# A change to a kernel

A Trainium2 kernel in raw Bass. Each change is traced through the code before it is run; then its result is given, and at the end why.

## The inputs

From the reference program:

~~~python
kernel_name = 'mk_adaln_d1_jaxref_r8_2fb08e'
~~~

The reference program's inputs, by name, type and shape:

~~~text
L0_attn_x: float32 [8, 1024, 128]
L0_attn_enc_q: float32 [8, 128, 16]
L0_attn_enc_v: float32 [8, 128, 16]
L0_attn_metric_w1: float32 [128, 64]
L0_attn_metric_b1: float32 [64]
L0_attn_metric_w2: float32 [64, 128]
L0_attn_metric_b2: float32 [128]
L0_attn_base_metric: float32 [8, 16]
L0_attn_hebb_U: float32 [8, 16, 4]
L0_attn_hebb_V: float32 [8, 4, 16]
L0_attn_decoder: float32 [128, 128]
L0_ffn_Wr: float32 [8, 128]
L0_ffn_A: float32 [8, 64, 128]
L0_ffn_Bw: float32 [8, 128, 64]
L0_c: float32 [8, 128]
L0_wmod: float32 [128, 768]
~~~

## The kernel

This version passes the check below. Parts that the changes do not touch are left out, as marked.

~~~python
from contextlib import ExitStack
import numpy as np
import concourse.bass as bass
from concourse import mybir
ALU = mybir.AluOpType
ACT = mybir.ActivationFunctionType
F32 = mybir.dt.float32
BF16 = mybir.dt.bfloat16
AX_X = mybir.AxisListType.X
P = 128
NB, T, D = 8, 1024, 128
NH, HD = 8, 16
WIN, TOPK = 64, 32
RANK = 4
NE, ER = 8, 64
NR, NG = 4, 2
TP = T + WIN
CH = P
NCH = NB * T // CH
CPB = T // CH
HALF = 512
VD = HD + 1
SW = 3 * WIN + 2 * HD
BIG = 1e30
GONE = -1e4
EPS_LN = 1e-5
GATE2 = 0.2 * 0.2
C_ID = 0
C_MASK = C_ID + P
C_UNF = C_MASK + SW
C_ROW = C_UNF + 2 * WIN
C_SELN = C_ROW + 3
C_SELQ = C_SELN + NG * NH
C_SELE = C_SELQ + NR * HD
C_BLK = C_SELE + HD
C_EXP = C_BLK + NG * NR
C_END = C_EXP + NE * ER
def constants():
    c = np.zeros((P, C_END), np.float32)
    c[:, C_ID:C_ID + P] = np.eye(P, dtype=np.float32)
    i = (np.arange(P) % WIN)[:, None]
    late = (np.arange(P) >= WIN)[:, None]
    j = np.arange(WIN)[None, :]
    own = np.where(j > i, BIG, np.where(j == i, -BIG, 0.0))
    before = np.where(j > i, 0.0, BIG)
    none = np.zeros_like(own)
    first, middle, last = np.where(late, none, before), np.where(late, before, own), np.where(late, own, none)
    c[:, C_MASK:C_MASK + 3 * WIN] = np.concatenate([first, middle, last], 1)
    c[:, C_UNF:C_UNF + 2 * WIN] = np.concatenate([np.where(late, middle, first), np.where(late, last, middle)], 1) <= 0
    e = np.arange(P) % 32
    r = np.arange(P) // 32
    c[:, C_ROW] = np.where(e < HD, -2.0, 0.0)
    c[:, C_ROW + 1] = e == HD + 1
    c[:, C_ROW + 2] = (e == HD) | (e == HD + 1)
    for p in range(P):
        if e[p] < HD:
            for g in range(NG):
                c[p, C_SELN + g * NH + NG * r[p] + g] = -0.5
            c[p, C_SELQ + r[p] * HD + e[p]] = 1.0
            c[p, C_SELE + e[p]] = 1.0
    for h in range(NH):
        c[h * RANK:(h + 1) * RANK, C_BLK + (h % NG) * NR + h // NG] = 1.0
    for x in range(NE):
        c[x, C_EXP + x * ER:C_EXP + (x + 1) * ER] = 1.0
    return c
def adaln_block(nc, x, encq, encv, w1, b1, w2, b2, base, hebu, hebv, dec, wr, amat, bmat, cin, wmod, consts, out):
    ctx = ExitStack()
    def sb(name, shape, dt=F32):
        return ctx.enter_context(nc.sbuf_tensor(name, shape, dt))
    def sem(name):
        return ctx.enter_context(nc.semaphore(name))
    with ctx:
        con = sb("con", [P, C_END])
        encq_sb = sb("encq_sb", [P, NG, P])
        encv_sb = sb("encv_sb", [P, P])
        w1_sb = sb("w1_sb", [P, NG, 64])
        b1_sb = sb("b1_sb", [64, 1])
        w2_sb = sb("w2_sb", [64, NG, P])
        b2_sb = sb("b2_sb", [P, NG])
        base_sb = sb("base_sb", [P, NG])
        hebu_sb = sb("hebu_sb", [NH * RANK, HD])
        hebv_sb = sb("hebv_sb", [NH * RANK, HD])
        dec_sb = sb("dec_sb", [P, D])
        wr_sb = sb("wr_sb", [P, NE])
        a_sb = sb("a_sb", [P, 4, D])
        b_sb = sb("b_sb", [P, 4, D])
        c_sb = sb("c_sb", [P, NB])
        wmod_sb = sb("wmod_sb", [P, 6 * D])
        x0_sb = sb("x0_sb", [NB, D])
        ident = con[:, C_ID:C_ID + P]
        seln = con[:, C_SELN:C_SELN + NG * NH].rearrange("p (g h) -> p g h", g=NG)
        unf = con[:, C_UNF:C_UNF + 2 * WIN].rearrange("p (v j) -> p v j", v=2)
        ident_bf = sb("ident_bf", [P, P], BF16)
        mask_bf = sb("mask_bf", [P, SW], BF16)
        bias = sb("bias", [P, 4])
        hT_all = sb("hT_all", [P, NB * TP])
        qT_all = sb("qT_all", [P, NG, NB * TP])
        dec_b = sb("dec_b", [P, NB, D])
        g_b = sb("g_b", [P, NB, D])
        selheb = sb("selheb", [P, NG, 2, NR * HD])
        aS = sb("aS", [P, NG, NB])
        modT = sb("modT", [P, 6, NB])
        ec = sb("ec", [P, NB])
        sil = sb("sil", [P, NB])
        modn = sb("modn", [NB, 6 * D])
        gn = sb("gn", [NB, 2, D])
        gsgn = sb("gsgn", [NB, 2, D])
        gabs = sb("gabs", [NB, 2, D])
        udiag = sb("udiag", [NH * RANK, NG, NR, 32])
        vdiag = sb("vdiag", [NH * RANK, NG, NR, HD])
        key = sb("key", [P, 2, NH * WIN])
        big = sb("big", [P, 2, 2, NH * CH])
        xp = big[:, 0].rearrange("p s (u c d) -> p (s u) c d", u=2, c=4)
        xn = key[:].rearrange("p h (c d) -> p h c d", c=4)
        st_p = sb("st_p", [P, 4, 4, 6])
        mv_p = sb("mv_p", [P, 4, 4, 2])
        rs_p = sb("rs_p", [P, 4, 4])
        qsum = sb("qsum", [P, NG, 2, NB])
        qsum8 = sb("qsum8", [P, NG, NB])
        sig = sb("sig", [P, NG, NB])
        h1 = sb("h1", [64, NB])
        sp = sb("sp", [P, 8, NG * NB])
        z8 = sb("z8", [NB, 9, P])
        s8 = sb("s8", [NB, 24, 8])
        o0T = sb("o0T", [P, NB])
        h0T = sb("h0T", [P, NB])
        gateT = sb("gateT", [NE, NB])
        mI = sb("mI", [P, 4, D])
        gate_er = sb("gate_er", [P, 4, NB])
        bsc = big[:].rearrange("p a s (b d) -> p (a s) b d", b=NB)
        hst = sb("hst", [P, 2, 3 * WIN])
        tst = sb("tst", [P, 2, NG, CH])
        sst = sb("sst", [P, 2, NG, SW])
        sqs = sb("sqs", [P, 2, NG, 3 * WIN])
        nst = sb("nst", [NH, 2, 3 * WIN])
        work = sb("work", [P, 2, NH * WIN])
        m8 = sb("m8", [P, NH, 8])
        wun = big[:, 0].rearrange("p s (h j) -> p s h j", h=NH)
        wts = big[:, 1].rearrange("p s (h t) -> p s h t", h=NH)
        vst = sb("vst", [P, 4, NH, 2, VD])
        qh = sb("qh", [P, 4, NH, 2 * HD])
        cst = sb("cst", [P, 2, NH, VD])
        den = sb("den", [P, 2, NH])
        rden = sb("rden", [P, 2, NH])
        selm = sb("selm", [P, 2, NG, NH])
        n2 = sb("n2", [P, 4, NH])
        n2g = sb("n2g", [P, 4, NH])
        lnn = sb("lnn", [P, NH])
        rnn = sb("rnn", [P, 2, NH])
        gat = sb("gat", [P, 4, NH])
        hsc = sb("hsc", [P, NH])
        t1 = sb("t1", [P, NH * HD])
        t2 = sb("t2", [P, NH * HD])
        osp = sb("osp", [P, 2, NH * HD])
        oT = sb("oT", [P, 2, CH])
        xs = sb("xs", [P, 4, D])
        x2 = sb("x2", [P, 2, D])
        st_c = sb("st_c", [P, 6])
        mv_c = sb("mv_c", [P, 2, 2])
        lv_c = sb("lv_c", [P, 1])
        nm_c = sb("nm_c", [P, 1])
        nb_c = sb("nb_c", [P, 1])
        rs_c = sb("rs_c", [P, 2])
        n_c = sb("n_c", [P, 2, D])
        h2T = sb("h2T", [P, 2, CH])
        yo = sb("yo", [P, 2, D])
        psD = ctx.enter_context(nc.psum_tensor("psD", [P, 4, 512], F32))
        psW = ctx.enter_context(nc.psum_tensor("psW", [P, 2, 512], F32))
        psC = ctx.enter_context(nc.psum_tensor("psC", [P, 512], F32))
        psX = ctx.enter_context(nc.psum_tensor("psX", [P, 512], F32))
        pH = psD[:].rearrange("p r (g x) -> p (r g) x", g=NG)
        pQH = pH[:, :, 3 * WIN:SW]
        pV = psW[:, 1, 0:2 * P].rearrange("p (v x) -> p v x", v=2)
        pC = psC[:, 0:NH * 2 * VD]
        pO = psX[:, 2 * P:3 * P]
        pAtt = psX[:, 3 * P:4 * P]
        pN2 = psX[:, 0:P]
        pY = psX[:, P:2 * P]
        pN = psW[0:NH, 0, 0:3 * WIN]
        pNN = psW[:, 0, 3 * WIN:3 * WIN + NH]
        con_in = sem("con_in")
        c_in = sem("c_in")
        wq_in = sem("wq_in")
        wts_in = sem("wts_in")
        bias_set = sem("bias_set")
        bf_set = sem("bf_set")
        ec_ready = sem("ec_ready")
        sil_ready = sem("sil_ready")
        pmod_ready = sem("pmod_ready")
        modT_ready = sem("modT_ready")
        modn_ready = sem("modn_ready")
        dve_chain = sem("dve_chain")
        pool_chain = sem("pool_chain")
        gates_n_ready = sem("gates_n_ready")
        pgate_ready = sem("pgate_ready")
        gaw_ready = sem("gaw_ready")
        decb_ready = sem("decb_ready")
        diag_ready = sem("diag_ready")
        pheb_ready = sem("pheb_ready")
        selheb_ready = sem("selheb_ready")
        xp_in = [sem(f"xp_in{i}") for i in range(4)]
        mv_ready = sem("mv_ready")
        lnv_p = sem("lnv_p")
        rs_ready = sem("rs_ready")
        st_ready = sem("st_ready")
        xn_ready = sem("xn_ready")
        pT_ready = sem("pT_ready")
        hT_ready = sem("hT_ready")
        pq_ready = sem("pq_ready")
        q_ready = sem("q_ready")
        qsum8_ready = sem("qsum8_ready")
        pads_ready = sem("pads_ready")
        sig_ready = sem("sig_ready")
        pm1_ready = sem("pm1_ready")
        h1_ready = sem("h1_ready")
        pm2_ready = sem("pm2_ready")
        z_ready = sem("z_ready")
        sp_act = sem("sp_act")
        sp_dve = sem("sp_dve")
        aS_ready = sem("aS_ready")
        p0_ready = sem("p0_ready")
        r0_act = sem("r0_act")
        r0_dve = sem("r0_dve")
        r0_pe = sem("r0_pe")
        gb_free = sem("gb_free")
        bsc_ready = sem("bsc_ready")
        pG_ready = sem("pG_ready")
        gatew_ready = sem("gatew_ready")
        gb_ready = sem("gb_ready")
        ones_set = sem("ones_set")
        waits_alone = sem("waits_alone")
        opnd_ready = sem("opnd_ready")
        s_ready = sem("s_ready")
        pn_ready = sem("pn_ready")
        nst_ready = sem("nst_ready")
        rows_in = [sem("rows_in0"), sem("rows_in1")]
        dist_ready = sem("dist_ready")
        v_ready = sem("v_ready")
        outer_ready = sem("outer_ready")
        d2_ready = sem("d2_ready")
        ln_done = sem("ln_done")
        key_ready = sem("key_ready")
        vst_ready = sem("vst_ready")
        qhs_ready = sem("qhs_ready")
        picked = sem("picked")
        square_done = sem("square_done")
        wsel_ready = sem("wsel_ready")
        w_ready = sem("w_ready")
        wt_ready = sem("wt_ready")
        wts_ready = sem("wts_ready")
        c_ready = sem("c_ready")
        cst_ready = sem("cst_ready")
        den_done = sem("den_done")
        rden_ready = sem("rden_ready")
        nm_done = sem("nm_done")
        nb_done = sem("nb_done")
        rs_done = sem("rs_done")
        n2_ready = sem("n2_ready")
        n2g_ready = sem("n2g_ready")
        lnn_done = sem("lnn_done")
        rnn_ready = sem("rnn_ready")
        mix_step = sem("mix_step")
        osp_ready = sem("osp_ready")
        po_ready = sem("po_ready")
        oT_ready = sem("oT_ready")
        att_ready = sem("att_ready")
        xs_in = [sem(f"xs_in{i}") for i in range(4)]
        x2_ready = sem("x2_ready")
        stc_ready = sem("stc_ready")
        mvc_ready = sem("mvc_ready")
        lnc_done = sem("lnc_done")
        nc_ready = sem("nc_ready")
        pn2_ready = sem("pn2_ready")
        h2T_ready = sem("h2T_ready")
        y_ready = sem("y_ready")
        yo_ready = sem("yo_ready")
        out_in = [sem("out_in0"), sem("out_in1")]
        def need(eng, s, value):
            if isinstance(value, int) and value <= 0:
                return
            eng.wait_ge(s, value)
        def wait_alone(eng, s, value):
            if isinstance(value, int) and value <= 0:
                return
            eng.wait_ge(s, value)
            if not isinstance(value, int):
                eng.sem_inc(waits_alone, 1)
        ROWS_IN = 16 * (1 + NR + NG + NG)
        FIRST, LAST = -3, NCH + 2
        LOOP0, LOOP1, UNROLL = 5, 58, 4
        def steps(eng, step, routing=None):
            for i in range(FIRST, LOOP0):
                if routing and i <= 1:
                    routing(i)
                step(i, i % UNROLL)
            with eng.Fori(LOOP0, LOOP1, UNROLL) as i0:
                for u in range(UNROLL):
                    step(i0 + u, (LOOP0 + u) % UNROLL)
            for i in range(LOOP1 + UNROLL - 1, LAST + 1):
                step(i, i % UNROLL)
        def there(i, off):
            return not isinstance(i, int) or 0 <= i + off < NCH
        def column(k):
            return k * CH + (k // CPB) * WIN
        block = ctx.enter_context(nc.Block())
        @block.sync
        def _(sync):
            xh = x.rearrange("(n c p) d -> p n c d", c=4, p=P)
            for n in range(2):
                sync.dma_start(xp[:, n], xh[:, n]).then_inc(xp_in[n], 16)
            sync.dma_start(c_sb[:], cin).then_inc(c_in, 16)
            sync.dma_start(wmod_sb[:], wmod).then_inc(c_in, 16)
            sync.dma_start(con[:], consts).then_inc(con_in, 16)
            sync.dma_start(encq_sb[:], encq).then_inc(wq_in, 16)
            for n in range(2, 4):
                sync.dma_start(xp[:, n], xh[:, n]).then_inc(xp_in[n], 16)
            for dst, src in ((encv_sb, encv), (w1_sb, w1), (b1_sb, b1), (w2_sb, w2), (b2_sb, b2), (base_sb, base),
                             (hebu_sb, hebu), (hebv_sb, hebv), (dec_sb, dec), (wr_sb, wr), (a_sb, amat), (b_sb, bmat)):
                sync.dma_start(dst[:], src).then_inc(wts_in, 16)
            sync.dma_start(x0_sb[:], x.rearrange("(b t) d -> b t d", b=NB)[:, 0, :]).then_inc(wts_in, 16)
            with sync.Fori(4, 2 * NB - 3, 4) as n0:
                for u in range(4):
                    sync.wait_ge(xn_ready, n0 - 3 + u)
                    sync.dma_start(xp[:, u], xh[:, bass.ds(n0 + u, 1)].squeeze(1)).then_inc(xp_in[u], 16)
            xc = x.rearrange("(n p) d -> p n d", p=P)
            oc = out.rearrange("(n p) d -> p n d", p=P)
            def step(i, ph):
                k = i - 3
                if there(i, -3):
                    s = (ph - 3) % 2
                    sync.wait_ge(yo_ready, k + 1)
                    sync.dma_start(oc[:, bass.ds(k, 1)].squeeze(1), yo[:, s]).then_inc(out_in[s], 16)
                k, s = i + 3, (ph + 3) % 2
                if there(i, 3):
                    c0 = column(k)
                    need(sync, dist_ready, k - 1)
                    sync.dma_start(hst[:, s], hT_all[:, bass.ds(c0, 3 * WIN)]).then_inc(rows_in[s], 16)
                    for r in range(NR):
                        rows = slice(32 * r, 32 * r + HD + 1)
                        sync.dma_start(tst[rows, s], qT_all[rows, :, bass.ds(c0 + WIN, CH)]).then_inc(rows_in[s], 16)
                    sync.wait_ge(nst_ready, k + 1)
                    for g in range(NG):
                        sync.dma_start(sst[HD:P:32, s, g, 0:3 * WIN], nst[g:NH:NG, s]).then_inc(rows_in[s], 16)
                    for g in range(NG):
                        sync.dma_start(tst[HD + 1:P:32, s, g], nst[g:NH:NG, s, WIN:3 * WIN]).then_inc(rows_in[s], 16)
                k = i + 1
                if there(i, 1):
                    need(sync, att_ready, k - 3)
                    sync.dma_start(xs[:, (ph + 1) % 4], xc[:, bass.ds(k, 1)].squeeze(1)).then_inc(xs_in[(ph + 1) % 4], 16)
# ... lines 350 to 357 left out
        def _(pool):
            links = [0]
            def link(ins):
                links[0] += 1
                ins.then_inc(pool_chain, 1)
                pool.wait_ge(pool_chain, links[0])
# ... lines 364 to 366 left out
            for s in range(4):
                nc.gpsimd.memset(vst[:, s, :, :, HD:VD], 1.0).then_inc(ones_set, 1)
            pool.wait_ge(con_in, 16)
            nc.gpsimd.tensor_copy(sst[:, :, :, 3 * WIN:3 * WIN + HD].rearrange("p s g e -> p (s g) e"),
                                  con[:, C_SELE:C_SELE + HD].unsqueeze(1).broadcast_to([P, 2 * NG, HD])).then_inc(ones_set, 1)
            nc.gpsimd.tensor_copy(ident_bf[:], ident).then_inc(bf_set, 1)
            nc.gpsimd.tensor_copy(mask_bf[:], con[:, C_MASK:C_MASK + SW]).then_inc(bf_set, 1)
            pool.wait_ge(wts_in, 16 * 13)
            pool.wait_ge(ones_set, 1)
            hk = NH * RANK
            for g in range(NG):
                blk = con[0:hk, C_BLK + g * NR:C_BLK + (g + 1) * NR].unsqueeze(2).broadcast_to([hk, NR, HD])
                for dst, src in ((udiag[:, g, :, 0:HD], hebu_sb), (vdiag[:, g], hebv_sb)):
                    nc.gpsimd.tensor_tensor(dst, src[:].unsqueeze(1).broadcast_to([hk, NR, HD]), blk,
                                            ALU.mult).then_inc(diag_ready, 1)
            with pool.Fori(0, NB) as b:
                c0 = b * TP
                pool.wait_ge(hT_ready, 2 * b + 1)
                nc.gpsimd.tensor_copy(hT_all[:, bass.ds(c0, WIN)],
                                      hT_all[:, bass.ds(c0 + WIN, 1)].broadcast_to([P, WIN])).then_inc(pads_ready, 1)
                pool.wait_ge(q_ready, 4 * b + 2)
                nc.gpsimd.tensor_copy(qT_all[:, :, bass.ds(c0, WIN)],
                                      qT_all[:, :, bass.ds(c0 + WIN, 1)].broadcast_to([P, NG, WIN])).then_inc(pads_ready, 1)
            pool.wait_ge(pads_ready, 2 * NB)
            pool.wait_ge(q_ready, 4 * NB)
            def step(i, ph):
                k, s, s4 = i - 2, ph % 2, (ph - 2) % 4
                if there(i, -2):
                    q, hb = qh[:, s4, :, 0:HD], qh[:, s4, :, HD:2 * HD]
                    h3 = "p (h e) -> p h e"
                    pool.wait_ge(rnn_ready, k + 1)
                    nc.gpsimd.tensor_tensor(hsc[:], gat[:, s4], rnn[:, s], ALU.mult).then_inc(mix_step, 1)
                    pool.wait_ge(cst_ready, 2 * (k + 1))
                    nc.gpsimd.tensor_tensor(t1[:].rearrange(h3, h=NH), cst[:, s, :, 0:HD], q, ALU.mult).then_inc(mix_step, 1)
                    pool.wait_ge(mix_step, 5 * k + 1)
                    nc.gpsimd.tensor_tensor(t2[:].rearrange(h3, h=NH), hb, hsc[:].unsqueeze(2).broadcast_to([P, NH, HD]),
                                            ALU.mult).then_inc(mix_step, 1)
                    pool.wait_ge(mix_step, 5 * k + 3)
                    nc.gpsimd.tensor_tensor(t2[:].rearrange(h3, h=NH), t2[:].rearrange(h3, h=NH), q, ALU.mult).then_inc(mix_step, 1)
                    pool.wait_ge(rden_ready, k + 1)
                    nc.gpsimd.tensor_tensor(t1[:].rearrange(h3, h=NH), t1[:].rearrange(h3, h=NH),
                                            rden[:, s].unsqueeze(2).broadcast_to([P, NH, HD]), ALU.mult).then_inc(mix_step, 1)
                    need(pool, po_ready, k - 1)
                    pool.wait_ge(mix_step, 5 * k + 5)
                    nc.gpsimd.tensor_tensor(osp[:, s], t1[:], t2[:], ALU.add).then_inc(osp_ready, 1)
                k, s, s4 = i - 1, (ph - 1) % 2, (ph - 1) % 4
                if there(i, -1):
                    need(pool, wt_ready, 8 * (k - 1))
                    for w in range(2):
                        pool.wait_ge(wsel_ready, 2 * k + 1 + w)
                        heads = slice(4 * w, 4 * w + 4)
                        nc.gpsimd.tensor_tensor(
                            wun[:, s, heads].rearrange("p h (v j) -> p h v j", v=2),
                            work[:, s].rearrange("p (h j) -> p h j", h=NH)[:, heads].unsqueeze(2).broadcast_to([P, 4, 2, WIN]),
                            unf.unsqueeze(1).broadcast_to([P, 4, 2, WIN]), ALU.mult).then_inc(w_ready, 1)
                k, s = i + 3, (ph + 3) % 2
                if there(i, 3):
                    b, c0 = k // CPB, column(k)
                    win = qT_all[:, :, bass.ds(c0, 3 * WIN)]
                    wait_alone(pool, pn_ready, k - 1)
                    nc.gpsimd.tensor_tensor(sqs[:, s], win, win, ALU.mult).then_inc(opnd_ready, 1)
                    if isinstance(i, int) and i == FIRST:
                        pool.wait_ge(aS_ready, 1)
                    wait_alone(pool, dist_ready, k - 1)
                    nc.gpsimd.tensor_tensor(sst[:, s, :, 0:3 * WIN], qT_all[:, :, bass.ds(c0, 3 * WIN)],
                                            aS[:, :, bass.ds(b, 1)].broadcast_to([P, NG, 3 * WIN]), ALU.mult).then_inc(s_ready, 1)
                    nc.gpsimd.tensor_tensor(selm[:, s], seln, aS[:, :, bass.ds(b, 1)].broadcast_to([P, NG, NH]),
                                            ALU.mult).then_inc(opnd_ready, 1)
                k, s4 = i + 1, (ph + 1) % 4
                if there(i, 1):
                    wait_alone(pool, n2_ready, k + 1)
                    wait_alone(pool, rnn_ready, k - 3)
                    nc.gpsimd.tensor_scalar(gat[:, s4], n2[:, s4], GATE2, 0.1, ALU.is_gt, ALU.mult).then_inc(n2g_ready, 1)
                    nc.gpsimd.tensor_scalar(n2g[:, s4], n2[:, s4], 1e-18, None, ALU.max).then_inc(n2g_ready, 1)
            def routing(i):
                if i == 0:
                    pool.wait_ge(r0_dve, 10)
                    for kt in range(2, 4):
                        nc.gpsimd.tensor_tensor(bsc[:, kt], b_sb[:, kt].unsqueeze(1).broadcast_to([P, NB, D]),
                                                gate_er[:, kt].unsqueeze(2).broadcast_to([P, NB, D]), ALU.mult).then_inc(bsc_ready, 1)
                if i == 1:
                    pool.wait_ge(pG_ready, 2)
            steps(pool, step, routing)
        @block.scalar
        def _(act):
# ... lines 452 to 455 left out
            def logvar(n, u):
                act.wait_ge(mv_ready, 4 * n + 4)
                nc.scalar.activation(rs_p[:, u], mv_p[:, u, :, 1], ACT.Ln, bias=bias[:, 0:1]).then_inc(lnv_p, 1)
            def invstd(n, u):
                act.wait_ge(lnv_p, n + 1)
                nc.scalar.activation(rs_p[:, u], rs_p[:, u], ACT.Exp, scale=-0.5).then_inc(rs_ready, 1)
# ... lines 462 to 464 left out
            act.wait_ge(pmod_ready, 1)
            nc.scalar.activation(modT[:].rearrange("p j b -> p (j b)"), psC[:, 0:6 * NB], ACT.Copy).then_inc(modT_ready, 1)
            act.wait_ge(pmod_ready, 2)
            for j in range(2):
# ... lines 469 to 471 left out
            def columns(n):
                return bass.ds((n // 2) * TP + WIN + (n % 2) * HALF, HALF)
            def to_hT(n, u):
                b = n // 2
                act.wait_ge(pT_ready, n + 1)
                nc.scalar.activation(hT_all[:, columns(n)], psW[:, u % 2], ACT.Identity, bias=modT[:, 0, bass.ds(b, 1)],
                                     scale=modT[:, 1, bass.ds(b, 1)]).then_inc(hT_ready, 1)
            def to_q(n, u):
                for g in range(NG):
                    act.wait_ge(pq_ready, 2 * n + g + 1)
                    nc.scalar.activation(qT_all[:, g, columns(n)], psD[:, 2 * (u % 2) + g], ACT.Relu,
                                         bias=con[:, C_ROW + 2:C_ROW + 3],
                                         accum_out=qsum[:, g, u % 2, bass.ds(n // 2, 1)]).then_inc(q_ready, 1)
            to_hT(0, 0)
            act.wait_ge(pheb_ready, 2)
            for g in range(NG):
                nc.scalar.activation(selheb[:, g, 1], psX[:, 256 + g * 64:320 + g * 64], ACT.Copy).then_inc(selheb_ready, 1)
            for s in range(2):
                nc.scalar.activation(sst[:, s, :, 3 * WIN + HD:SW], psX[:, 384:384 + NG * HD].rearrange("p (g e) -> p g e", g=NG),
                                     ACT.Copy).then_inc(selheb_ready, 1)
            logvar(2, 2)
# ... lines 493 to 507 left out
            act.wait_ge(pm1_ready, 1)
            nc.scalar.activation(h1[:], psX[0:64, 0:NB], ACT.Gelu, bias=b1_sb[:]).then_inc(h1_ready, 1)
            act.wait_ge(p0_ready, 1)
            nc.scalar.activation(z8[:, 0:2].rearrange("p a b -> p (a b)"), psW[0:NB, 1, 0:256], ACT.Copy).then_inc(r0_act, 1)
# ... lines 512 to 523 left out
            def routing(i):
                if i == -2:
                    act.wait_ge(r0_dve, 4)
                    nc.scalar.activation(s8[:, 7, 0:1], s8[:, 6, 1:2], ACT.Ln, bias=bias[0:NB, 0:1]).then_inc(r0_act, 1)
                    act.wait_ge(r0_act, 5)
                    nc.scalar.activation(s8[:, 7, 1:2], s8[:, 7, 0:1], ACT.Exp, scale=-0.5).then_inc(r0_act, 1)
                    act.wait_ge(r0_dve, 7)
                    nc.scalar.activation(s8[:, 11], s8[:, 8], ACT.Exp, bias=s8[:, 10, 0:1]).then_inc(r0_act, 1)
            def step(i, ph):
                def weights(w):
                    if there(i, -1):
                        wk = work[:, (ph - 1) % 2, w * 4 * WIN:(w + 1) * 4 * WIN]
                        act.wait_ge(picked, 16 * (i - 1) + 15 + w)
                        nc.scalar.activation(wk, wk, ACT.Square).then_inc(square_done, 1)
                        act.wait_ge(square_done, 2 * (i - 1) + 1 + w)
                        nc.scalar.activation(wk, wk, ACT.Exp, scale=-1.0).then_inc(wsel_ready, 1)
# ... lines 540 to 563 left out
                def to_wts(w):
                    if there(i, -1):
                        act.wait_ge(wt_ready, 8 * (i - 1) + 4 * w + 4)
                        need(act, c_ready, i - 2)
                        nc.scalar.activation(wts[:, (ph - 1) % 2, 4 * w:4 * w + 4].rearrange("p h t -> p (h t)"), psW[:, w],
                                             ACT.Copy).then_inc(wts_ready, 1)
# ... lines 570 to 596 left out
                if there(i, -3):
                    act.wait_ge(y_ready, k + 1)
                    need(act, out_in[s], 16 * (k // 2))
                    nc.scalar.activation(yo[:, s], pY, ACT.Copy).then_inc(yo_ready, 1)
                k, s, s4 = i - 1, (ph - 1) % 2, (ph - 1) % 4
                if there(i, -1):
# ... lines 603 to 628 left out
        def _(dve):
            links = [0]
            def link(ins):
                links[0] += 1
                ins.then_inc(dve_chain, 1)
                dve.wait_ge(dve_chain, links[0])
            v = nc.vector
            def stats(n, u):
                dve.wait_ge(xp_in[u], 16 * (n // 4) + 16)
                for c in range(4):
                    v.bn_stats(st_p[:, u, c], xp[:, u, c]).then_inc(st_ready, 1)
                for c in range(4):
                    wait_alone(dve, st_ready, 4 * n + c + 1)
                    v.bn_aggr(mv_p[:, u, c], st_p[:, u, c]).then_inc(mv_ready, 1)
            def normalise(n, u):
                dve.wait_ge(rs_ready, n + 1)
                need(dve, pT_ready, n - 1)
                for c in range(4):
                    last = v.tensor_scalar(xn[:, u % 2, c], xp[:, u, c], mv_p[:, u, c, 0:1],
                                           rs_p[:, u, c:c + 1], ALU.subtract, ALU.mult)
                last.then_inc(xn_ready, 1)
            def every_8th(b):
                dve.wait_ge(q_ready, 4 * b + 4)
                v.tensor_reduce(qsum8[:, :, bass.ds(b, 1)], qT_all[:, :, bass.ds(b * TP + WIN, T // 8, step=8)],
                                AX_X, ALU.add).then_inc(qsum8_ready, 1)
# ... lines 654 to 676 left out
            for g in range(NG):
                v.tensor_copy(selheb[:, g, 0], con[:, C_SELQ:C_SELQ + NR * HD]).then_inc(selheb_ready, 1)
            for n in range(2, 4):
                stats(n + 2, (n + 2) % 4)
# ... lines 681 to 699 left out
            def gate_weights(pr):
                dve.wait_ge(pgate_ready, pr + 1)
                two = slice(2 * pr, 2 * pr + 2)
                gate_ps = psC[:].rearrange("p (b u d) -> p b u d", b=2, u=2)
                v.tensor_tensor(dec_b[:, two], dec_sb[:].unsqueeze(1).broadcast_to([P, 2, D]), gate_ps[:, :, 0], ALU.mult)
                v.tensor_copy(g_b[:, two], gate_ps[:, :, 1]).then_inc(gatew_ready, 1)
            dve.wait_ge(wts_in, 16 * 13)
# ... lines 707 to 709 left out
            for g in range(NG):
                link(v.tensor_scalar(z[:, g], psX[:, 64 + g * NB:64 + (g + 1) * NB], b2_sb[:, g:g + 1], 0.1, ALU.add, ALU.mult))
            for g in range(NG):
                last = v.tensor_scalar(z[:, g], z[:, g], base_sb[:, g:g + 1], None, ALU.add)
# ... lines 714 to 733 left out
            link(v.scalar_tensor_tensor(out=sp[:, 7], in0=sp[:, 0], scalar=0.0, in1=sp[:, 6], op0=ALU.max, op1=ALU.add))
            v.tensor_scalar(aS[:].rearrange("p g b -> p (g b)"), sp[:, 7], con[:, C_ROW:C_ROW + 1],
                            con[:, C_ROW + 1:C_ROW + 2], ALU.mult, ALU.add).then_inc(aS_ready, 1)
            dve.wait_ge(r0_act, 4)
            link(v.tensor_tensor(s8[:, 5], s8[:, 4], s8[:, 3], ALU.mult))
            link(v.tensor_tensor(z8[:, 4].rearrange(h3, h=NH), hb0.rearrange(h3, h=NH),
                                 s8[:, 5].unsqueeze(2).broadcast_to([NB, NH, HD]), ALU.mult))
            total = TOPK * float(np.exp(-np.sqrt(1e-8)))
            link(v.scalar_tensor_tensor(out=z8[:, 5], in0=v0, scalar=total / (total + 1e-8), in1=z8[:, 4],
                                        op0=ALU.mult, op1=ALU.add))
            v.tensor_tensor(z8[:, 6], z8[:, 5], q0, ALU.mult).then_inc(r0_dve, 1)
            dve.wait_ge(r0_pe, 1)
            v.tensor_copy(o0T[:], psX[:, 128:128 + NB]).then_inc(r0_dve, 1)
            gate_weights(2)
            dve.wait_ge(r0_pe, 2)
            link(v.tensor_tensor(z8[:, 7], psX[0:NB, 256:384], gn[:, 0], ALU.mult))
            link(v.tensor_tensor(z8[:, 7], z8[:, 7], x0_sb[:], ALU.add))
            link(v.bn_stats(s8[:, 9, 0:6], z8[:, 7]))
# ... lines 752 to 755 left out
            dve.wait_ge(r0_pe, 3)
            link(v.tensor_tensor(h0T[:], psX[:, 136:136 + NB], modT[:, 4], ALU.mult))
            v.tensor_tensor(h0T[:], h0T[:], modT[:, 3], ALU.add).then_inc(r0_dve, 1)
            def routing(i):
                if i == -1:
                    dve.wait_ge(r0_pe, 4)
                    lg = s8[:, 8]
                    link(v.tensor_copy(lg, psX[0:NB, 144:144 + NE]))
                    link(v.max(s8[:, 9], lg))
                    v.tensor_scalar(s8[:, 10, 0:1], s8[:, 9, 0:1], -1.0, None, ALU.mult).then_inc(r0_dve, 1)
# ... lines 766 to 781 left out
                    dve.wait_ge(r0_pe, 5)
                    v.tensor_copy(gateT[:], psX[0:NE, 152:152 + NB]).then_inc(r0_dve, 1)
                    dve.wait_ge(r0_pe, 6)
                    v.tensor_copy(gate_er[:].rearrange("p k b -> p (k b)"), psX[:, 160:160 + 4 * NB]).then_inc(r0_dve, 1)
                if i == 0:
                    dve.wait_ge(r0_dve, 10)
                    for kt in range(2):
                        v.tensor_tensor(bsc[:, kt], b_sb[:, kt].unsqueeze(1).broadcast_to([P, NB, D]),
                                        gate_er[:, kt].unsqueeze(2).broadcast_to([P, NB, D]), ALU.mult).then_inc(bsc_ready, 1)
                if i == 1:
                    expert_matrices(0)
            def expert_matrices(half):
                four = slice(4 * half, 4 * half + 4)
                dve.wait_ge(pG_ready, half + 1)
                need(dve, gb_ready, half)
                link(v.tensor_tensor(mI[:], (psC, psX)[half][:].rearrange("p (b d) -> p b d", b=4),
                                     ident.unsqueeze(1).broadcast_to([P, 4, D]), ALU.add))
                v.tensor_tensor(g_b[:, four], g_b[:, four], mI[:], ALU.mult).then_inc(gb_ready, 1)
            def rounds(i, ph, rnd, between=None, late=None):
# ... lines 801 to 810 left out
                    wait_alone(dve, picked, 16 * i + 4 * rnd + 1 + half)
                    if late and half == 1:
                        late()
                    for h in range(4 * half, 4 * half + 4):
                        cols = slice(h * WIN, (h + 1) * WIN)
                        last = v.match_replace(work[:, s, cols], m8[:, h], src[:, cols], GONE)
                    last.then_inc(picked, 1)
            def step(i, ph):
                if there(i, 0):
                    dve.wait_ge(key_ready, i + 1)
                    rounds(i, ph, 0, lambda: wait_alone(dve, w_ready, 2 * (i - 1)))
                    if isinstance(i, int) and i == 1:
                        expert_matrices(1)
                if there(i, 0):
                    rounds(i, ph, 1)
                k, s = i + 1, (ph + 1) % 2
                if there(i, 1):
                    dve.wait_ge(qhs_ready, k + 1)
                    e = key[:, s].rearrange("p (h j) -> p h j", h=NH)
                    v.scalar_tensor_tensor(out=e, in0=pH[:, :, WIN:2 * WIN], scalar=0.0, in1=e, op0=ALU.max, op1=ALU.min).then_inc(d2_ready, 1)
                if there(i, 0):
                    rounds(i, ph, 2)
                if there(i, -2):
                    dve.wait_ge(x2_ready, i - 1)
                    v.bn_stats(st_c[:], x2[:, ph % 2]).then_inc(stc_ready, 1)
                def between():
                    if there(i, -2):
                        wait_alone(dve, stc_ready, i - 1)
                        wait_alone(dve, nc_ready, i - 3)
                        v.bn_aggr(mv_c[:, ph % 2], st_c[:]).then_inc(mvc_ready, 1)
                    if there(i, -1):
                        s = (ph - 1) % 2
                        dve.wait_ge(cst_ready, 2 * i)
                        need(dve, rden_ready, i - 2)
                        v.tensor_scalar(den[:, s], cst[:, s, :, HD], 1e-8, None, ALU.add).then_inc(den_done, 1)
                def late():
                    if there(i, -1):
                        dve.wait_ge(den_done, i)
                        v.reciprocal(rden[:, (ph - 1) % 2], den[:, (ph - 1) % 2]).then_inc(rden_ready, 1)
                if there(i, 0):
                    rounds(i, ph, 3, between, late)
                else:
                    between()
                    late()
            steps(dve, step, routing)
        @block.tensor
        def _(pe):
            mm = nc.tensor.matmul
            pe.wait_ge(sil_ready, 1)
            for j in range(6):
                last = mm(psC[:, j * NB:(j + 1) * NB], wmod_sb[:, j * D:(j + 1) * D], sil[:], start=True, stop=True)
            last.then_inc(pmod_ready, 1)
            for j in range(2):
                last = mm(psW[0:NB, j, 0:384], sil[:], wmod_sb[:, j * 384:(j + 1) * 384], start=True, stop=True)
            last.then_inc(pmod_ready, 1)
            pe.wait_ge(con_in, 16)
            pe.wait_ge(wq_in, 16)
            pe.wait_ge(modn_ready, 2)
            def to_pT(n, u):
                pe.wait_ge(xn_ready, n + 1)
                need(pe, hT_ready, n - 1)
                for c in range(4):
                    last = nc.tensor.transpose(psW[:, u % 2, c * P:(c + 1) * P], xn[:, u % 2, c], ident)
                last.then_inc(pT_ready, 1)
            def to_pq(n, u):
                pe.wait_ge(hT_ready, n + 1)
                for g in range(NG):
                    mm(psD[:, 2 * (u % 2) + g], encq_sb[:, g],
                       hT_all[:, bass.ds((n // 2) * TP + WIN + (n % 2) * HALF, HALF)],
                       start=True, stop=True).then_inc(pq_ready, 1)
            to_pT(0, 0)
            to_pT(1, 1)
            pe.wait_ge(diag_ready, 2 * NG)
            for g in range(NG):
                mm(psX[:, 384 + g * HD:384 + (g + 1) * HD], udiag[:, g].rearrange("k r e -> k (r e)"), hebv_sb[:],
                   start=True, stop=True)
                mm(psX[:, 256 + g * 64:320 + g * 64], udiag[:, g].rearrange("k r e -> k (r e)"),
                   vdiag[:, g].rearrange("k r e -> k (r e)"), start=True, stop=True).then_inc(pheb_ready, 1)
            to_pq(0, 0)
            with pe.Fori(1, 2 * NB - 6, 4) as n0:
                for u in range(4):
                    to_pT(n0 + u + 1, u)
                    to_pq(n0 + u, u + 1)
            for n in range(2 * NB - 3, 2 * NB):
                if n + 1 < 2 * NB:
                    to_pT(n + 1, n + 1)
                to_pq(n, n)
            def gate_rows(pr):
                pe.wait_ge(gates_n_ready, 1)
                need(pe, gatew_ready, pr)
                for j in range(2):
                    last = mm(psC[:, j * 256:(j + 1) * 256], con[0:NB, 2 * pr + j:2 * pr + j + 1].broadcast_to([NB, P]),
                              gn[:].rearrange("b u d -> b (u d)"), start=True, stop=True)
                last.then_inc(pgate_ready, 1)
            gate_rows(0)
            pe.wait_ge(wts_in, 16 * 13)
            pe.wait_ge(sig_ready, 1)
            pe.wait_ge(selheb_ready, 2 * NG + 2)
            for g in range(NG):
                last = mm(psX[0:64, 0:NB], w1_sb[:, g], sig[:, g], start=(g == 0), stop=(g == NG - 1))
            last.then_inc(pm1_ready, 1)
            pe.wait_ge(q_ready, 4 * NB)
            first = slice(WIN, NB * TP, TP)
            for g in range(NG):
                o = psW[0:NB, 1, 0:256].rearrange("p (a r g e) -> p a r g e", a=2, r=NR, g=NG)[:, :, :, g]
                mm(o, qT_all[:, g, first], selheb[:, g].rearrange("p a (r e) -> p a r e", r=NR), start=True, stop=True)
            mm(psW[0:NB, 1, 256:384], hT_all[:, first], encv_sb[:], start=True, stop=True).then_inc(p0_ready, 1)
            pe.wait_ge(h1_ready, 1)
            for g in range(NG):
                last = mm(psX[:, 64 + g * NB:64 + (g + 1) * NB], w2_sb[:, g], h1[:], start=True, stop=True)
            last.then_inc(pm2_ready, 1)
            gate_rows(1)
            gate_rows(2)
            pe.wait_ge(bf_set, 2)
            pe.wait_ge(ones_set, 6)
            def routing(i):
                if i == -2:
                    pe.wait_ge(z_ready, 1)
                    pe.wait_ge(r0_dve, 2)
                    nc.tensor.transpose(psX[:, 128:128 + NB], z8[:, 6], con[0:NB, 0:NB]).then_inc(r0_pe, 1)
                    pe.wait_ge(r0_dve, 3)
                    mm(psX[0:NB, 256:384], o0T[:], dec_sb[:], start=True, stop=True).then_inc(r0_pe, 1)
                    gate_rows(3)
                    pe.wait_ge(r0_dve, 5)
                    nc.tensor.transpose(psX[:, 136:136 + NB], z8[:, 8], con[0:NB, 0:NB]).then_inc(r0_pe, 1)
                    pe.wait_ge(r0_dve, 6)
                    mm(psX[0:NB, 144:144 + NE], h0T[:], wr_sb[:], start=True, stop=True).then_inc(r0_pe, 1)
                if i == -1:
                    pe.wait_ge(r0_dve, 8)
                    nc.tensor.transpose(psX[0:NE, 152:152 + NB], s8[:, 20], con[0:NB, 0:NB]).then_inc(r0_pe, 1)
                    pe.wait_ge(r0_dve, 9)
                    for kt in range(4):
                        last = mm(psX[:, 160 + kt * NB:160 + (kt + 1) * NB], con[0:NE, C_EXP + kt * P:C_EXP + (kt + 1) * P],
                                  gateT[:], start=True, stop=True)
                    last.then_inc(r0_pe, 1)
                if i == 0:
                    pe.wait_ge(bsc_ready, 4)
                    pe.wait_ge(gatew_ready, NB // 2)
                    for half, bank in enumerate((psC, psX)):
                        for kt in range(4):
                            last = mm(bank[:], a_sb[:, kt], bsc[:, kt, 4 * half:4 * half + 4].rearrange("p b d -> p (b d)"),
                                      start=(kt == 0), stop=(kt == 3))
                        last.then_inc(pG_ready, 1)
            def bank_of(r):
                return psD[:, r].rearrange("p (g x) -> p g x", g=NG)
            def masks(r):
                mm(bank_of(r)[:, :, 0:SW], ident_bf[:], mask_bf[:].unsqueeze(1).broadcast_to([P, NG, SW]), start=True,
                   stop=False, skip_group_check=True)
            def distances(s):
                for g in range(NG):
                    for r in range(NR):
                        strip = slice(32 * r, 32 * r + HD + 2)
                        last = mm(bank_of(r)[:, g, 0:SW], tst[strip, s, g], sst[strip, s, g], start=False,
                                  stop=(g == NG - 1), skip_group_check=True)
                return last
            def step(i, ph):
                def weights_T(w):
                    k, s = i - 1, (ph - 1) % 2
                    if there(i, -1):
                        pe.wait_ge(w_ready, 2 * k + 1 + w)
                        if w == 0:
                            need(pe, nst_ready, min(k + 4, NCH) if isinstance(k, int) else k + 4)
                        need(pe, wts_ready, 2 * k - 1 + w)
                        if w == 1:
                            need(pe, vst_ready, min(k + 3, NCH) if isinstance(k, int) else k + 3)
                        for h in range(4 * w, 4 * w + 4):
                            nc.tensor.transpose(psW[:, w, (h % 4) * P:(h % 4 + 1) * P], wun[:, s, h],
                                                ident).then_inc(wt_ready, 1)
                weights_T(0)
                s, x4 = ph % 2, (ph - 2) % 4
                if there(i, -2):
                    k = i - 2
                    pe.wait_ge(xs_in[x4], 16 * (k // 4) + 16)
                    pe.wait_ge(oT_ready, k + 1)
                    mm(pAtt, ident, xs[:, x4], start=True, stop=False)
                    mm(pAtt, oT[:, s], dec_b[:, bass.ds(k // CPB, 1)].squeeze(1), start=False, stop=True).then_inc(att_ready, 1)
                weights_T(1)
                k, s = i - 3, (ph - 3) % 2
                if there(i, -3):
                    pe.wait_ge(nc_ready, k + 1)
                    need(pe, x2_ready, min(k + 2, NCH) if isinstance(k, int) else k + 2)
                    nc.tensor.transpose(pN2, n_c[:, s], ident).then_inc(pn2_ready, 1)
                k, s, s4 = i - 1, (ph - 1) % 2, (ph - 1) % 4
                if there(i, -1):
                    if isinstance(i, int) and i == 1:
                        pe.wait_ge(gb_ready, 2)
                    need(pe, cst_ready, 2 * k)
                    pe.wait_ge(vst_ready, k + 1)
                    for h in range(NH):
                        if h % 4 == 0:
                            pe.wait_ge(wts_ready, 2 * k + 1 + h // 4)
                        last = mm(pC[:, h * 2 * VD:(h + 1) * 2 * VD], wts[:, s, h],
                                  vst[:, s4, h].rearrange("p v e -> p (v e)"), start=True, stop=True)
                    last.then_inc(c_ready, 1)
                k, s = i - 3, (ph - 3) % 2
                if there(i, -3):
                    pe.wait_ge(h2T_ready, k + 1)
                    mm(pY, ident, x2[:, s], start=True, stop=False)
                    mm(pY, h2T[:, s], g_b[:, bass.ds(k // CPB, 1)].squeeze(1), start=False, stop=True).then_inc(y_ready, 1)
                k, s = i + 3, (ph + 3) % 2
                if there(i, 3):
                    pe.wait_ge(opnd_ready, 2 * (k + 1))
                    need(pe, nst_ready, k)
                    need(pe, wts_ready, 2 * (k - 3))
                    for g in range(NG):
                        mm(pN, selm[:, s, g], sqs[:, s, g], start=(g == 0), stop=(g == NG - 1))
                    for g in range(NG):
                        last = mm(pNN, sqs[:, s, g, WIN:3 * WIN], seln[:, g], start=(g == 0), stop=(g == NG - 1))
                    last.then_inc(pn_ready, 1)
                k, s = i + 2, (ph + 2) % 2
                if there(i, 2):
                    pe.wait_ge(rows_in[s], ROWS_IN * (k // 2) + ROWS_IN)
                    need(pe, vst_ready, k)
                    need(pe, wts_ready, 2 * (k - 2))
                    for v in range(2):
                        last = mm(pV[:, v], hst[:, s, v * WIN:(v + 2) * WIN], encv_sb[:], start=True, stop=True)
                    last.then_inc(v_ready, 1)
                    need(pe, d2_ready, k)
                    for r in range(NR):
                        masks(r)
                    distances(s).then_inc(dist_ready, 1)
                if there(i, -1):
                    pe.wait_ge(osp_ready, i)
                    need(pe, yo_ready, i - 2)
                    nc.tensor.transpose(pO, osp[:, (ph - 1) % 2], ident).then_inc(po_ready, 1)
            steps(pe, step, routing)
def kernel(**inputs):
    import concourse.bacc as bacc
    from concourse.bass_utils import run_bass_kernel_spmd
    a = {k.replace("L0_", ""): np.asarray(v) for k, v in inputs.items()}
    def padded(w):
        w = w.reshape(w.shape[:-1] + (NR, NG, HD))
        w = np.moveaxis(w, -2, -3)
        w = np.pad(w, [(0, 0)] * (w.ndim - 1) + [(0, 32 - HD)])
        return w.reshape(w.shape[:-3] + (NG, P))
    encq = a["attn_enc_q"].transpose(1, 0, 2).reshape(D, P)
    arrays = {
        "x": a["attn_x"].reshape(NB * T, D),
        "encq": padded(encq),
        "encv": a["attn_enc_v"].transpose(0, 2, 1).reshape(P, D).T,
        "w1": padded(a["attn_metric_w1"].T).transpose(2, 1, 0),
        "b1": a["attn_metric_b1"].reshape(64, 1),
        "w2": padded(a["attn_metric_w2"]),
        "b2": padded(a["attn_metric_b2"]).T,
        "base": padded(a["attn_base_metric"].reshape(P)).T,
        "hebu": a["attn_hebb_U"].transpose(0, 2, 1).reshape(NH * RANK, HD),
        "hebv": a["attn_hebb_V"].reshape(NH * RANK, HD),
        "dec": a["attn_decoder"],
        "wr": a["ffn_Wr"].T,
        "amat": a["ffn_A"].reshape(4, P, D).transpose(1, 0, 2),
        "bmat": a["ffn_Bw"].transpose(0, 2, 1).reshape(4, P, D).transpose(1, 0, 2),
        "cin": a["c"].T,
        "wmod": a["wmod"],
        "consts": constants(),
    }
    nc = bacc.Bacc("TRN2", target_bir_lowering=False, num_devices=1)
    arrays = {f"in_{k}": np.ascontiguousarray(v) for k, v in arrays.items()}
    args = [nc.dram_tensor(k, v.shape, F32, kind="ExternalInput").ap() for k, v in arrays.items()]
    args.append(nc.dram_tensor("out_0", (NB * T, D), F32, kind="ExternalOutput").ap())
    adaln_block(nc, *args)
    r = run_bass_kernel_spmd(nc, [arrays], core_ids=[0])
    return r.results[0]["out_0"].reshape(NB, T, D)
~~~

## The check

Each version is built for the chip and then run in the instruction-level simulator with its race detector on. The run must end, and the outputs must be finite and agree with the reference within bounds. A version can fail by a data race, a semaphore race, a deadlock, NaN or inf, wrong values, a read of memory that it has not written, or a refusal by the build. The simulator fills memory that was never written with NaN and refuses most reads of bytes that still belong to an earlier tile. The race detector takes semaphore waits and drains, with what follows from them, as order. Queue order serves between TensorE's matmuls and transposes, except in the row-tile case below; on another engine it does not order a compute instruction's write after an earlier compute instruction's read, whatever the distance. It also counts as data races, when nothing orders them, two engines on one PSUM bank and 32-partition quadrant, reads included; two matmuls from different row tiles of one tiling mode into one bank and quadrant; and two Pool instructions in which different Q7 cores both read or both write the same 16 partitions, the cores being counted from each operand's start partition. A wait on an engine's compute instruction covers its earlier compute instructions. Most reads of SBUF or PSUM bytes last written under another tensor's name are refused, padding included.

## Change 1, to the kernel above

~~~diff
--- before.py
+++ after.py
@@ -173,6 +173,7 @@
         pV = psW[:, 1, 0:2 * P].rearrange("p (v x) -> p v x", v=2)
         pC = psC[:, 0:NH * 2 * VD]
         pO = psX[:, 2 * P:3 * P]
+        pIdle = psC[0:1, NH * 2 * VD:512]
         pAtt = psX[:, 3 * P:4 * P]
         pN2 = psX[:, 0:P]
         pY = psX[:, P:2 * P]
@@ -963,6 +964,8 @@
                         last = mm(bank_of(r)[:, g, 0:SW], tst[strip, s, g], sst[strip, s, g], start=False,
                                   stop=(g == NG - 1), skip_group_check=True)
                 return last
+            def keep_clock():
+                mm(pIdle, con[:, 0:1], con[:, 0:512 - NH * 2 * VD], start=True, stop=True)
             def step(i, ph):
                 def weights_T(w):
                     k, s = i - 1, (ph - 1) % 2
@@ -1030,6 +1033,10 @@
                         masks(r)
                     distances(s).then_inc(dist_ready, 1)
                 if there(i, -1):
+                    keep_clock()
+                    keep_clock()
+                    keep_clock()
+                    keep_clock()
                     pe.wait_ge(osp_ready, i)
                     need(pe, yo_ready, i - 2)
                     nc.tensor.transpose(pO, osp[:, (ph - 1) % 2], ident).then_inc(po_ready, 1)
~~~

### Trace

1. The hunks in order.
 - Hunk 1: `pIdle = psC[0:1, NH * 2 * VD:512]`, a new view of bank psC, partition 0. NH*2*VD = 8*2*17 = 272, so columns 272..511, 240 wide.
 - Hunk 2: `keep_clock()`, one fp32 matmul from `con[:, 0:1]` and `con[:, 0:240]` into `pIdle`, with no wait and no increment.
 - Hunk 3: four calls in the PE step under `there(i, -1)`, after the distances block and before `pe.wait_ge(osp_ready, i)`. No semaphore count changes.

2. Legality of the operands. K = 128, M = 1, N = 240; the output is [1, 240], 960 bytes inside one 2 KiB bank, starting at column 272. Both operands are SBUF fp32 and the output is PSUM. `con` has more than 240 columns (C_MASK alone runs from 128 to 352). Nothing here is refused.

3. Are the read bytes written? `con` is filled by one DMA, and PE waits `pe.wait_ge(con_in, 16)` in its prologue. No printed line writes `con` again, so NaN or a stale read does not arise.

4. Do the new writes damage values? The columns of `pC` are 0..271, disjoint from 272..511. By the Trainium skill's PSUM rules, `start=True` clears written bits over the bank and quadrant 0, not the data. The C matmuls each use `start=True, stop=True` and have finished as groups, and no group in psC is open at the calls. Values are kept.

5. Row tiles. The idle matmul takes all 128 rows; the K=18 strips of `distances` write psD, not psC. The neighbours on PE are those strips before and the transpose into `pO` (psX) after. No row-tile conflict in psC.

6. Earlier readers of psC. `gate_weights` and `expert_matrices(0)` read it on DVE. The calls first run at i = 1, where PE has passed `pe.wait_ge(gb_ready, 2)`; both expert halves come after DVE's gate reads in what they wait for. Those readers are closed.

7. The reader of `pC` in the loop. PE writes C of chunk k = i-1 and signals `last.then_inc(c_ready, 1)`. Something then copies `pC` into `cst`, giving `cst_ready` two increments per chunk. No printed DVE step line copies it, and Pool cannot access PSUM, so the copy belongs to ACT, in a left-out part. It spans partition 0, hence quadrant 0 of the same bank. Question: is that copy finished before `keep_clock()` of the same step? Disjoint columns do not help: the collision rule goes by bank and quadrant.

8. Trip i = 1 (k = 0): `need(pe, cst_ready, 2 * k)` asks for 0, so it is skipped. Middle trip i = 30 (k = 29): the wait is for 58, which is chunks 0..28. The copy of chunk 29 raises it to 60. Only the next step's wait, `2 * 30`, asks for 60, and `osp_ready` >= 30, which goes through Pool's `cst_ready` wait for 60, stands after the four calls.

9. Could another wait between carry it? At i = 30, `opnd_ready` 68 comes from Pool step 30, whose earlier cst wait is 2*29 = 58. `d2_ready` 32 comes from DVE step 30 before `between()`, where `dve.wait_ge(cst_ready, 2 * i)` asks for 60; it does need `qhs_ready` 32, whose place on the scalar queue is left out. `rows_in` concerns rows issued in sync step 29, and `wts_ready` 60 precedes C itself.

10. Last trip i = 64 (k = 63): `there(i, 3)` and `there(i, 2)` are false, so the waits on `opnd_ready`, `rows_in`, `vst_ready` and `d2_ready` vanish. Between `c_ready` and the first idle matmul only `pe.wait_ge(h2T_ready, 62)` remains. The h2T evacuation for chunk 61 needs `pn2_ready`, which PE gives before C, so nothing in its data depends on the copy of chunk 63. Only a copy placed before it on the scalar queue would give order. Those lines are left out, so this one route stays open.

11. Progress. The idle matmuls wait for nothing and increment nothing, so no cycle and no ambiguous count is added.

12. Weighing. Values, initialisation, shapes and counts hold. The exposed place is psC quadrant 0: a PE write without a wait, right after C has been handed over, against the `cst` copy. The printed waits reach only the previous chunk's copy, and the one for the current chunk comes after the calls. The forecast is a PSUM bank race, first possible at i = 1; it would pass only if hidden scalar-queue order puts the copy before h2T or qhs.

Verdict before the run: it fails with a data race (chance of passing: 17 in 100).

### Result

The version failed with a data race.

~~~text
PsumBankConflict: PSUM bank conflict (core 0): PE WRITE(psC) and the earlier Activation READ(psC) both use PSUM bank 6, partitions 0-31, and nothing orders them: the earlier instruction is Activation instruction #132 and engine PE is only synchronized with Activation instructions through #129.
Prior Instruction I-1466 : ACT Activation wait:S[c_ready]>=1 out=[dt.float32@cst_set:[[272, 64], [1, 136]]] in=[dt.float32@psC_set:[[512, 64], [34, 8], [1, 17]], 0, 1, 0] func=ActivationFunctionType.Copy  update:S[cst_ready]++1
Current Instruction I-4548 :  PE Matmult out=[dt.float32@psC_set+272:[[512, 1], [1, 240]]] in=[dt.float32@con_set:[[1099, 128], [1, 240]], dt.float32@con_set:[[1099, 128], [1, 1]]] start_tensor_calc=True stop_tensor_calc=True tile_size=(128, 32) tile_position=(0, 0) 
~~~

## Trying a fix

Step 8 found this: PE's idle write at `psC+272` meets the Activation read of bank 6, partitions 0-31, gated by `c_ready` >= 1. PE is synchronized through Activation #129, short of #132. The calls need `cst_ready` at `2 * i` first, keeping them ahead of the `osp_ready` wait.

~~~diff
--- before.py
+++ after.py
@@ -1034,4 +1034,5 @@
                     distances(s).then_inc(dist_ready, 1)
                 if there(i, -1):
+                    pe.wait_ge(cst_ready, 2 * i)
                     keep_clock()
                     keep_clock()
~~~

Step i handles chunk i-1, so `2 * i` counts both its copies; chunk i's copies wait for a later `c_ready`, which also covers the idle writes. Pool already needs `cst_ready` `2 * i` before raising `osp_ready` to i, and PE signals nothing between the two waits, so no cycle is added. At i = 64 the count is 128, all copies. The remaining risk is a second bank conflict from a left-out psC reader, which looks small. Chance of passing: 94 in 100.

The patched version passed the check.

The run confirms that `pe.wait_ge(cst_ready, 2 * i)` removes the reported conflict and that no left-out reader of psC brings up a second one; the patched version was not run on a chip. The patch cures the fault: all four matmuls stay, now ordered after the copies. It gives up their overlap with those copies, leaving them to fill the rest of the wait for `osp_ready`. That `2 * i` counts two copies rests on left-out lines.

## Why change 1 failed

The check and the Trainium skill's PSUM page both go by bank and quadrant, reads included, so spare columns give no protection. Before the change, PE next wrote this bank with the following chunk's `pC` matmuls, behind `need(pe, cst_ready, 2 * k)`.

A chip would be exposed too: the skill says an overlap raises `PSUM_COLLISION` and mostly corrupts the reader's data. Whether the two accesses overlap in time on a chip was not tried.

The trace in hindsight. The forecast was right. Steps 7 and 8 decided it, and they hold: same bank and quadrant, and a wait that reaches only the previous chunk's copy.

Step 7 inferred that Activation copies `pC` in a left-out part; the message confirms it for partitions 0-63. Steps 9 and 10 left the hidden place of `qhs_ready` and h2T on the scalar queue open. The result settles this for chunk 0, whose copy is covered by no wait ahead of the reported idle matmul of step i = 1; for i = 64 the message shows nothing. The pass of the patched version fits step 8, which named the missing count as `2 * i` at i = 30.

To carry over. When an added matmul writes spare columns of a PSUM bank, look for every other engine's latest access to that bank and quadrant, and check that a wait ahead of the matmul covers that access, directly or through other waits; a wait that covers only the previous chunk's access is not enough. Check also that the next access by another engine waits for the matmul.
